# A change to a kernel

A Trainium2 kernel in raw Bass. Each change is traced through the code before it is run; then its result is given, and at the end why.

## The inputs

The reference program's inputs, by name, type and shape:

~~~text
L0_attn_x: float32 [2, 2048, 256]
L0_attn_cos: float32 [512, 128]
L0_attn_sin: float32 [512, 128]
L0_attn_Wq: float32 [256, 1024]
L0_attn_Wk: float32 [256, 3072]
L0_attn_Wv: float32 [256, 3072]
L0_attn_Wb: float32 [256, 24]
L0_attn_Wa: float32 [256, 8]
L0_attn_A_log: float32 [8]
L0_attn_dt_bias: float32 [8]
L0_attn_conv_q: float32 [1024, 4]
L0_attn_conv_k: float32 [3072, 4]
L0_attn_conv_v: float32 [3072, 4]
L0_attn_Wg: float32 [256, 1024]
L0_attn_rms_weight: float32 [128]
L0_attn_Wo: float32 [1024, 256]
L0_ffn_gate_w: float32 [8, 256]
L0_ffn_gate_b: float32 [8]
L0_ffn_up_w: float32 [8, 816, 256]
L0_ffn_up_b: float32 [8, 816]
L0_ffn_gp_w: float32 [8, 816, 256]
L0_ffn_gp_b: float32 [8, 816]
L0_ffn_down_w: float32 [8, 256, 816]
L0_ffn_down_b: float32 [8, 256]
~~~

## The kernel

This version passes the check below. Parts that the changes do not touch are left out, as marked.

~~~python
from contextlib import ExitStack
import numpy as np
import concourse.bass as bass
from concourse import mybir
F32 = mybir.dt.float32
F16 = mybir.dt.float16
BF16 = mybir.dt.bfloat16
U16 = mybir.dt.uint16
U32 = mybir.dt.uint32
I32 = mybir.dt.int32
ALU = mybir.AluOpType
ACT = mybir.ActivationFunctionType
AX = mybir.AxisListType
P = 128
B, T, D = 2, 2048, 256
KT = D // P
H, NH, DH = 8, 3, 128
TAPS = 4
CH = 32
UN = 8
TB = CH * UN
NTB = T // TB
NIT = B * H * NTB
XW = T + TAPS
PW = TB + TAPS - 1
NTILE = 2 * NH + 2
NCONV = NTILE - 1
HC = NTILE * DH
LEVELS = 7
E, F = 8, 816
FT = -(-F // P)
FP = FT * P
NTT = B * T // P
NB = B * T // 512
QUARTER = KT * FP // 4
NPIECE = 12 * E
# ... lines 37 to 42 stand in the diff
R_KQ = 4
R_V = 2
R_ROWS = 4
R_INV = 4
R_GATE = 4
R_SQ = 1
R_LEV = 1
R_W = 3
R_RAW = 2
R_PACC = 2
R_O = 2
STAGES = 8
WR = 3
MASKED = -30000.0
EPS_K, EPS_RMS, EPS_LN = 1e-6, 1e-5, 1e-5
def constants():
    p = np.arange(P)
    j, t = p // CH, p % CH
    o = 4 * t + j
    before = (o[:, None] < o[None, :]) & (j[:, None] < NH)
# ... lines 63 to 67 left out
        later, earlier = o[:, None], o[None, :]
# ... lines 69 to 76 left out
    c = np.concatenate([ident, neg, later_t, upto_t, ones, same, (p[:, None] < p[None, :]).astype(np.float32),
                        np.broadcast_to(row.astype(np.float32), (P, row.size))], 1)
# ... lines 79 to 81 left out
def half(t, l, later):
# ... lines 83 to 91 left out
def at_least(eng, sem, value):
    if isinstance(value, int) and value <= 0:
        return
    eng.wait_ge(sem, value)
def build(nc, x_t, x_rows, w_all, w_z, conv_w, a_log, dt_bias, rms_w, w_o, consts, masks,
          gate_w, gate_b, up_w, up_b, gp_w, gp_b, down_w, down_b, out):
    x_slots = nc.dram_tensor("x_slots", (E * B * T, D), F32).ap()
    y_slots = nc.dram_tensor("y_slots", (NSLOT * TS, D), F32).ap()
# ... lines 100 to 102 left out
    w_dram = nc.dram_tensor("w_parts_scratch", (H, P, 2 * KT * HC), U16).ap()
    ctx = ExitStack()
    with ctx:
        def sem(name):
            return ctx.enter_context(nc.semaphore(name))
        attention_scope = ExitStack()
        scope = attention_scope
        def sb(name, shape, dt):
            return scope.enter_context(nc.sbuf_tensor(name, shape, dt))
        bank = [ctx.enter_context(nc.psum_tensor(f"bank{i}", [P, 512], F32)) for i in range(8)]
# ... lines 113 to 115 left out
        conv_sb = sb("conv_sb", [P, H, NCONV, TAPS], F32)
# ... lines 117 to 125 left out
        no_rows = sb("no_rows", [P, 2 * D], F32)
        with ExitStack() as setup_scope:
# ... lines 128 to 136 left out
            beta = sb("beta", [P, B * H, T // CH], F32)
            g_full = sb("g_full", [P, B * H, T // CH], F32)
            work_a = sb("work_a", [P, B * H, T // CH], F32)
            work_b = sb("work_b", [P, B * H, T // CH], F32)
            g_hi = sb("g_hi", [P, B * H, T // CH], BF16)
            alog_sb = sb("alog_sb", [96, H], F32)
            dt_sb = sb("dt_sb", [96, H], F32)
            consts_in, x_in, z_in, small_in, x_split_a, x_split_b = map(
                sem, ("consts_in", "x_in", "z_in", "small_in", "x_highs", "x_lows"))
# ... lines 146 to 152 left out
            with nc.Block() as block:
                @block.sync
                def _(sp):
                    sp.dma_start(x_stage[:].rearrange("p a b c -> p (a b c)"), x_t).then_inc(x_in, 16)
# ... lines 157 to 169 left out
                    for h in range(H):
                        sp.wait_ge(w_low, h + 1)
                        sp.dma_start(w_dram[h], w_pair[h % WR][:].rearrange("p a b c -> p (a b c)")).then_inc(w_stored[h % WR], 16)
                        if h + WR < H:
                            load_head(h + WR)
                    for i in range(WR):
                        sp.wait_ge(w_stored[i], 16 * len(range(i, H, WR)))
                    sp.wait_ge(x_stored, 16)
                @block.gpsimd
                def _(pool):
                    for h in range(H):
                        pool.wait_ge(w_high, h + 1)
                        nc.gpsimd.tensor_tensor(w_pair[h % WR][:, 1].bitcast(BF16), w_stage[:, h % WR],
                                                w_pair[h % WR][:, 0].bitcast(F16), ALU.subtract).then_inc(w_low, 1)
                @block.scalar
                def _(act):
                    def weight_high(h):
# ... lines 187 to 189 left out
                        nc.scalar.activation(w_pair[h % WR][:, 0].bitcast(F16), w_stage[:, h % WR], ACT.Copy).then_inc(w_high, 1)
                    act.wait_ge(z_in, 16)
                    nc.scalar.activation(wz_parts[:, 0].bitcast(F16), wz_stage[:], ACT.Copy).then_inc(wz_high, 1)
                    act.wait_ge(x_in, 16)
                    for k in range(KT):
                        nc.scalar.activation(x_parts[:, 0, k].bitcast(F16), x_stage[:, k], ACT.Copy).then_inc(x_split_a, 1)
                    act.wait_ge(small_in, 64)
                    nc.scalar.activation(alog_sb[:], alog_sb[:], ACT.Exp).then_inc(ac, 1)
                    nc.scalar.activation(neg_rms[:], rms_raw[:], ACT.Copy, scale=-1.0)
# ... lines 199 to 201 left out
                    nc.scalar.activation(beta[0:96], work_a[0:96], ACT.Exp).then_inc(ac, 1)
# ... lines 203 to 206 left out
                    nc.scalar.activation(work_a[0:96], work_a[0:96], ACT.Exp, scale=-1.0).then_inc(ac, 1)
# ... lines 208 to 210 left out
                    for i in range(6):
                        act.wait_ge(cum_done, i + 1)
                        kind, half = i // 2, i % 2
# ... lines 214 to 219 left out
                def _(pe):
                    pe.wait_ge(x_split_b, KT)
                    pe.wait_ge(wz_low, 1)
                    for i in range(NB):
                        b, c0 = i // (NB // B), TAPS - 1 + (i % (NB // B)) * 512
                        first = True
                        for k in range(KT):
                            for wp, xp in ((0, 0), (0, 1), (1, 0)):
# ... lines 228 to 231 left out
                                first = False
# ... lines 233 to 235 left out
                    for i in range(6):
                        kind, half = i // 2, i % 2
                        w = (laterb, uptob, onesb)[kind]
                        rhs = g_parts[0:96, half * (NIT // 2):(half + 1) * (NIT // 2), :].rearrange("p a b -> p (a b)")
                        nc.tensor.matmul(bank[i][:], w[0:96, :], rhs, start=True, stop=True).then_inc(cum_done, 1)
                @block.vector
                def _(dve):
                    v = nc.vector
                    dve.wait_ge(wz_high, 1)
                    v.tensor_tensor(wz_parts[:, 1].bitcast(BF16), wz_stage[:], wz_parts[:, 0].bitcast(F16),
                                    ALU.subtract).then_inc(wz_low, 1)
                    for k in range(KT):
                        dve.wait_ge(x_split_a, k + 1)
                        v.tensor_tensor(x_parts[:, 1, k].bitcast(BF16), x_stage[:, k], x_parts[:, 0, k].bitcast(F16),
                                        ALU.subtract).then_inc(x_split_b, 1)
# ... lines 251 to 260 left out
                    for i in range(NB):
                        dve.wait_ge(zp_done, i + 1)
                        v.tensor_copy(z_t[:, i * 512:(i + 1) * 512], bank[i][0:32, :]).then_inc(zt_done, 1)
# ... lines 264 to 274 left out
                    v.tensor_scalar(beta[0:96], beta[0:96], 1.0, None, ALU.add).then_inc(dv, 1)
# ... lines 276 to 288 left out
                    v.tensor_tensor(work_a[0:96], work_a[0:96], work_b[0:96], ALU.add).then_inc(dv, 1)
# ... lines 290 to 296 left out
                    v.tensor_scalar(g_full[0:96], g_full[0:96], -1.0, None, ALU.mult).then_inc(dv, 1)
# ... lines 298 to 304 left out
                    v.tensor_tensor(gf[0:96], gf[0:96], gh[0:96], ALU.subtract).then_inc(dv, 1)
# ... lines 306 to 309 left out
                    v.tensor_tensor(gp[64:96], gf[64:96], gh[64:96], ALU.subtract).then_inc(dv, 1)
# ... lines 311 to 314 left out
                    v.tensor_scalar(tables[:, :, 2, :], tables[:, :, 2, :], -1.0, None, ALU.mult).then_inc(dv, 1)
                    dve.wait_ge(dv, 13)
                    v.memset(tables[:, ::NTB, 2:4, 0:1], 0.0)
        with ExitStack() as loop_scope:
# ... lines 319 to 343 left out
            first = [sb(f"first{g}", [P, 4, P], F16) for g in range(2)]
# ... lines 345 to 376 left out
            class Count:
                def __init__(self, name, order):
                    self.sem, self.order, self.places = sem(name), order, [key for key, _ in order]
                def upto(self, key, n):
                    place = self.places.index(key)
                    slot = n + self.order[place][1]
                    return 1 + sum(min(max(slot - s + (i < place), 0), NIT) for i, (_, s) in enumerate(self.order))
            def done(eng, count, key, n, *more):
                if n >= 0:
                    eng.wait_ge(count.sem, count.upto(max((key,) + more, key=lambda k: count.upto(k, NIT // 2)), n))
# ... lines 387 to 487 left out
            with nc.Block() as block:
# ... lines 489 to 545 left out
                def _(pe):
                    mm = nc.tensor.matmul
                    @at_stage
                    def project(c, k):
# ... lines 550 to 557 left out
                        first = True
                        for kt in range(KT):
                            for wp, xp in ((0, 0), (0, 1), (1, 0)):
# ... lines 561 to 564 left out
                                first = False
# ... lines 566 to 783 left out
                def _(act):
# ... lines 785 to 855 left out
                    def keep_w(c, k):
                        done(act, sol_made, c, k.n)
                        a(w_sol[k.i % R_W][:, c], chain(k), ACT.Copy).then_inc(sol_kept.sem, 1)
# ... lines 859 to 870 left out
                    def var_root(k):
                        act.wait_ge(var_ln_made, k.n + 1)
                        at_least(act, scaled, k.n)
                        a(rstd[:], ln_v[:], ACT.Exp, scale=-0.5).then_inc(rstd_made, 1)
# ... lines 875 to 938 left out
                def _(dve):
# ... lines 940 to 953 left out
                    def tap(c, i, k):
                        at = CHANNELS.index(c)
# ... lines 956 to 960 left out
                        v.scalar_tensor_tensor(acc, bank[at % 2][:, i:i + TB], conv_sb[:, k.h, c, i:i + 1], acc, ALU.mult,
                                               ALU.add).then_inc(tap_step.sem if i < TAPS - 1 else tapped.sem, 1)
                    @at_stage
                    def small_sq(k):
                        done(dve, rows_made, "norms", k.n)
                        v.tensor_scalar(k_sq[k.i % 2][0:96], ROWS[0:96, 0:UN], EPS_K, None, ALU.add).then_inc(rows_kept.sem, 1)
                    @at_stage
                    def small_r(k):
                        done(dve, rows_kept, "norms", k.n)
                        v.reciprocal(r2[k.i % 2][:], k_sq[k.i % 2][:]).then_inc(small_step.sem, 1)
                    @at_stage
                    def small_c(k):
                        done(dve, small_step, "reciprocal", k.n)
                        v.tensor_tensor(c_n[k.i % 2][:], r2[k.i % 2][:], tables[:, k.place, 0, :], ALU.mult)
                        v.tensor_tensor(c_k[k.i % 2][:], r2[k.i % 2][:], tables[:, k.place, 1, :], ALU.mult).then_inc(small_step.sem, 1)
# ... lines 976 to 988 left out
                    def first_level(g, k):
                        done(dve, high_made, g, k.n)
                        v.tensor_tensor(half(first[g][:], 0, 1), half(n_high[k.i % 2][g][:], 0, 1),
                                        half(mask4(0), 0, 1), ALU.mult).then_inc(first_made.sem, 1)
# ... lines 993 to 1013 left out
                    def keep_fix(g, k):
                        done(dve, x_made, ("fix", g), k.n)
                        v.scalar_tensor_tensor(inv_t[k.i % R_INV][:, 4 * g:4 * g + 4].rearrange("p a b -> p (a b)"),
                                               invt[k.i % R_LEV][g][:].rearrange("p a b -> p (a b)"), 2.0, LEVX[:],
                                               ALU.mult, ALU.add).then_inc(x_kept.sem, 1)
                    @at_stage
                    def right_side(c, k):
# ... lines 1021 to 1023 left out
                        v.scalar_tensor_tensor(rhs[k.i % 2][:], chain(k), tables[:, k.place, 2, c:c + 1],
                                               v_rows[k.i % R_ROWS][:, c], ALU.mult, ALU.add).then_inc(rhs_made.sem, 1)
# ... lines 1026 to 1032 left out
                    def sum_squares(k):
# ... lines 1034 to 1036 left out
                        v.scalar_tensor_tensor(v_sum[:], o_sum[:], 1.0 / (EPS_RMS * DH * DH), ROWS[:, 0:2], ALU.mult, ALU.add)\
                            .then_inc(rows_kept.sem, 1)
                    @at_stage
                    def gated_outputs(k):
# ... lines 1041 to 1043 left out
                        v.scalar_tensor_tensor(y_buf[k.i % 2][:], ROWS[:, 0:TB], neg_rms[:, 0:1], gate[k.i % R_GATE][:],
                                               ALU.mult, ALU.mult).then_inc(rows_kept.sem, 1)
# ... lines 1046 to 1109 left out
                def _(pool):
                    tt = nc.gpsimd.tensor_tensor
                    @at_stage
                    def g_rows(k):
                        done(pool, tt_made, "decays", k.n - 1)
                        tt(g_upto[:], g_parts[0:96, k.place, :, None].broadcast_to([96, UN, CH]),
                           uptob[0:96, None, 0:CH].broadcast_to([96, UN, CH]), ALU.mult).then_inc(g_made, 1)
                    @at_stage
                    def spread_decay(g, k):
                        done(pool, tt_kept, "decays", k.n)
                        done(pool, rows_kept, ("gram", g), k.n - 1)
                        tt(decay[:, 4 * g:4 * g + 4], decay_tok[:, 4 * g:4 * g + 4, None, :].broadcast_to([P, 4, 4, CH]),
                           cst[:, C_SAME].rearrange("p (o a b) -> p o a b", o=1, a=4).broadcast_to([P, 4, 4, CH]), ALU.add)\
                            .then_inc(spread.sem, 1)
                    @at_stage
                    def square(k):
# ... lines 1126 to 1128 left out
                        tt(squares[k.i % R_SQ][:], keys, keys, ALU.mult).then_inc(squared, 1)
                    @at_stage
                    def square_q(k):
# ... lines 1132 to 1134 left out
                        tt(q_sq[k.i % R_GATE][:], queries, queries, ALU.mult).then_inc(q_squared, 1)
                    @at_stage
                    def tap(c, i, k):
                        acc, src = pool_acc[turn_of(c, k, ON_POOL, R_PACC)][:], raw_in[turn_of(c, k, ON_POOL, R_RAW)][:, i:i + TB]
                        if i == 0:
                            done(pool, silu_done, *before(c, k, ON_POOL, R_PACC))
                            done(pool, raw_kept, c, k.n)
                            nc.gpsimd.tensor_scalar(acc, src, conv_sb[:, k.h, c, 0:1], None, ALU.mult).then_inc(pool_step.sem, 1)
                            return
                        at = TAPS * len(ON_POOL) * k.n + TAPS * ON_POOL.index(c) + i
                        done(pool, pool_step, (c, i - 1), k.n)
                        nc.gpsimd.tensor_scalar(tap_now[:], src, conv_sb[:, k.h, c, i:i + 1], None, ALU.mult).then_inc(scaled_tap, 1)
                        pool.wait_ge(scaled_tap, at - at // TAPS)
                        tt(acc, tap_now[:], acc, ALU.add).then_inc(pool_step.sem if i < TAPS - 1 else pool_tapped.sem, 1)
                    @at_stage
                    def minus_one(g, k):
                        done(pool, rows_kept, ("gram", g), k.n)
                        tt(n_t[g][:], n_t[g][:], cst[:, C_ID, None, :].broadcast_to([P, 4, P]), ALU.subtract)\
                            .then_inc(minus_made.sem, 1)
                    @at_stage
                    def low(g, k):
                        done(pool, high_made, g, k.n)
                        done(pool, tt_made, ("residual", g), k.n - 1)
                        tt(n_low[g][:], n_t[g][:], n_high[k.i % 2][g][:], ALU.subtract).then_inc(low_made.sem, 1)
                    @at_stage
                    def scale_outputs(k):
                        pool.wait_ge(rstd_made, k.n + 1)
                        done(pool, rows_made, "outputs", k.n - 1)
                        tt(o_norm[:], o_rows[k.i % R_O][:], rstd[:, :, None].broadcast_to([P, 2, P]), ALU.mult).then_inc(scaled, 1)
                    @at_stage
                    def piece(k):
                        e, c = k.tb, k.i % (B * H) - 1
# ... lines 1167 to 1175 left out
                        tt(e_pair[i][:, 1].bitcast(BF16), e_raw[i][:], e_pair[i][:, 0].bitcast(F16), ALU.subtract).then_inc(e_low, 1)
# ... lines 1177 to 1182 left out
                        square(k[0])
                        g_rows(k[0])
                        spread_decay(0, k[0])
                        spread_decay(1, k[0])
                        minus_one(0, k[0])
                        minus_one(1, k[0])
                        tap(6, 0, k[0])
                        tap(6, 1, k[0])
                        low(0, k[0])
                        square_q(k[1])
                    run_bodies(body)
        attention_scope.close()
        experts(nc, ctx, bank, y_dram, e_dram, x_slots, y_slots, x_rows, w_o, consts, gate_w, gate_b, up_w, up_b, gp_w, gp_b,
                down_w, down_b, out)
def experts(nc, ctx, bank, y_dram, e_dram, x_slots, y_slots, x_rows, w_o, consts, gate_w, gate_b, up_w, up_b, gp_w, gp_b,
            down_w, down_b, out):
    def sem(name):
# ... lines 1200 to 1210 stand in the diff
    mv = sb("mv", [P, NTT, 2], F32)
    sd = sb("sd", [P, NTT], F32)
    rs = sb("rs", [P, NTT], F32)
    eps_ln = sb("eps_ln", [P, 1], F32)
    idf = sb("idf", [P, P], F32)
    gw = sb("gw", [P, KT, E], F32)
    gb = sb("gb", [P, E], F32)
    rank = sb("rank", [P, R_END], F32)
    beforeb = sb("beforeb", [P, P], BF16)
    onesb2 = sb("onesb2", [P, P], BF16)
    logits = sb("logits", [P, NTT, E], F32)
    prob = sb("prob", [P, GRP, E], F32)
    tmp = sb("tmp", [P, GRP, E], F32)
    zmax = sb("zmax", [P, GRP], F32)
    zsum = sb("zsum", [P, GRP], F32)
    top = sb("top", [P, GRP, 8], F32)
    topi = sb("topi", [P, GRP, 8], U32)
    topf = sb("topf", [P, GRP, 8], F32)
    idx = sb("idx", [P, E], F32)
    sel = sb("sel", [P, 2, GRP, E], F32)
    either = sb("either", [P, GRP, E], BF16)
    ranks = sb("ranks", [P, GRP, E], F32)
    slot_f = sb("slot_f", [P, 2, NTT], F32)
    slot = sb("slot", [P, 2, NTT], U32)
    share = sb("share", [P, 2, NTT], F32)
    base = [sb(f"base{i}", [P, E], F32) for i in range(2)]
    counts = sb("counts", [P, E], F32)
    over = sb("over", [P, E, 16], F32)
    tiles = sb("tiles", [P, E], F32)
    upto_e = sb("upto_e", [P, E, E], F32)
    ends = sb("ends", [P, E], F32)
    passed = sb("passed", [P, NSLOT, E], F32)
    skipped = sb("skipped", [P, NSLOT, E], F32)
    tile_e = sb("tile_e", [P, NSLOT], F32)
    tile_s = sb("tile_s", [P, NSLOT], F32)
    tile_r = sb("tile_r", [P, NSLOT], F32)
    plan = sb("plan", [1, 2, NSLOT], I32)
    starts = sb("starts", [P, E], F32)
    shift = sb("shift", [P, E], F32)
    jump = sb("jump", [P, E], F32)
    jumps = sb("jumps", [P, 2 * NTT, E - 1], F32)
# ... lines 1252 to 1258 stand in the diff
    sd_made = sem("sd_made")
    consts_b = sem("consts_b")
    rt, exped, r_top, ranked, slotted, scattered, based, planned = map(sem, (
        "route_step", "route_exp", "route_top", "ranked", "slotted", "scattered", "based", "planned"))
    RSTEPS = 17
    with nc.Block() as block:
        @block.sync
        def _(sp):
            for dst, src in ((wo[:].rearrange("p a b -> p (a b)"), w_o), (idf[:], consts[:, 0:P]),
                             (gw[:].rearrange("p a b -> p (a b)"), gate_w), (gb[:], gate_b),
                             (rank[:], consts[:, 6 * P:6 * P + R_END])):
# ... lines 1270 to 1281 stand in the diff
            nc.gpsimd.iota(topi[:, 0, :], pattern=[[1, E]], base=0, channel_multiplier=0).then_inc(idx_set, 1)
            pool.wait_ge(idx_set, 2)
# ... lines 1284 to 1290 stand in the diff
                            in_=x2[:, i], in_offset=None).then_inc(scattered, 16)
            pool.wait_ge(scattered, 16 * 2 * NTT)
        @block.scalar
        def _(act):
            act.wait_ge(idx_set, 2)
# ... lines 1296 to 1364 stand in the diff
            v = nc.vector
            def scale_rows(i):
                dve.wait_ge(sd_made, i + 1)
                v.reciprocal(rs[:, i:i + 1], sd[:, i:i + 1]).then_inc(rs_made, 1)
# ... lines 1369 to 1419 stand in the diff
            dve.wait_ge(idx_set, 3)
# ... lines 1421 to 1439 stand in the diff
            v.tensor_tensor(counts[:], base[NG % 2][:], rank[:, R_BASE:R_BASE + E], ALU.subtract).then_inc(planned, 1)
            dve.wait_ge(planned, 1)
            v.tensor_tensor(over[:], counts[:, :, None].broadcast_to([P, E, 16]),
                            rank[:, None, R_STEP:R_STEP + 16].broadcast_to([P, E, 16]), ALU.is_gt).then_inc(planned, 1)
            dve.wait_ge(planned, 2)
            v.tensor_reduce(tiles[:], over[:], AX.X, ALU.add).then_inc(planned, 1)
            dve.wait_ge(planned, 3)
            v.tensor_tensor(upto_e[:], rank[:, R_TRI:R_TRI + E * E].rearrange("p (a b) -> p a b", a=E),
                            tiles[:, None, :].broadcast_to([P, E, E]), ALU.mult).then_inc(planned, 1)
            dve.wait_ge(planned, 4)
            v.tensor_reduce(ends[:], upto_e[:], AX.X, ALU.add).then_inc(planned, 1)
            dve.wait_ge(planned, 5)
            v.tensor_tensor(passed[:], rank[:, R_TILE:R_TILE + NSLOT, None].broadcast_to([P, NSLOT, E]),
                            ends[:, None, :].broadcast_to([P, NSLOT, E]), ALU.is_ge).then_inc(planned, 1)
            dve.wait_ge(planned, 6)
            v.tensor_reduce(tile_e[:], passed[:], AX.X, ALU.add).then_inc(planned, 1)
            v.tensor_tensor(skipped[:], passed[:], tiles[:, None, :].broadcast_to([P, NSLOT, E]), ALU.mult).then_inc(planned, 1)
            dve.wait_ge(planned, 8)
            v.tensor_reduce(tile_s[:], skipped[:], AX.X, ALU.add).then_inc(planned, 1)
            v.tensor_scalar(tile_e[:], tile_e[:], float(E - 1), None, ALU.min).then_inc(planned, 1)
            dve.wait_ge(planned, 10)
            v.tensor_tensor(tile_s[:], rank[:, R_TILE:R_TILE + NSLOT], tile_s[:], ALU.subtract).then_inc(planned, 1)
            v.tensor_scalar(tile_r[:], tile_e[:], float(B * T), None, ALU.mult).then_inc(planned, 1)
            dve.wait_ge(planned, 12)
            v.scalar_tensor_tensor(tile_r[:], tile_s[:], float(TS), tile_r[:], ALU.mult, ALU.add).then_inc(planned, 1)
# ... lines 1465 to 1471 left out
    rows = [sb(f"rows{i}", [P, NS, D], F32) for i in range(2)]
# ... lines 1473 to 1478 left out
    y_sb = [sb(f"y_sb{i}", [P, NS, D], F32) for i in range(2)]
    w_in = [[sem(f"ew_in{k}_{i}") for i in range(2)] for k in range(3)]
    b_in = [sem("bias_in0"), sem("bias_in1")]
    x_in = [sem("rows_in0"), sem("rows_in1")]
# ... lines 1483 to 1491 left out
    with nc.Block() as block:
        @block.sync
        def _(sp):
            def load_rows(j):
# ... lines 1496 to 1498 left out
                sp.dma_start(rows[j % 2][:], x_slots[bass.ds(row, TS), :].rearrange("(s p) d -> p s d", p=P))\
                    .then_inc(x_in[j % 2], 16)
            for j in range(NSLOT):
# ... lines 1502 to 1511 left out
                for k in range(3):
                    if j >= 2:
                        if k == 0:
                            sp.wait_ge(gates, FT * (j - 1))
                        elif k == 2:
# ... lines 1517 to 1520 left out
        def _(pe):
            mm = nc.tensor.matmul
            def turn(j):
                pe.wait_ge(x_in[j % 2], 16 * (j // 2 + 1))
                if j:
                    pe.wait_ge(x_lo, j)
                for s in range(NS):
                    for k in range(KT):
                        last = nc.tensor.transpose(bank[6][:, k * TS + s * P:k * TS + (s + 1) * P],
                                                   rows[j % 2][:, s, k * P:(k + 1) * P], idf[:])
                last.then_inc(x_turned, 1)
            def up_gate(j):
                x = xp[j % 2]
                pe.wait_ge(x_lo, j + 1)
                for f in range(FT):
# ... lines 1536 to 1538 left out
                    for k in range(2):
# ... lines 1540 to 1542 left out
                        dst = bank[n % 4][:, k * TS:(k + 1) * TS]
                        for kt in range(KT):
                            cols = slice(kt * FP + f * P, kt * FP + (f + 1) * P)
                            hi, lo = w[:, 0, cols].bitcast(F16), w[:, 1, cols].bitcast(BF16)
                            mm(dst, hi, x[:, 0, kt].bitcast(F16), start=(kt == 0), stop=False)
                            mm(dst, hi, x[:, 1, kt].bitcast(BF16), start=False, stop=False)
                            last = mm(dst, lo, x[:, 0, kt].bitcast(F16), start=False, stop=(kt == KT - 1))
# ... lines 1550 to 1552 left out
            def down(j):
# ... lines 1554 to 1560 left out
                for s in range(NS):
                    dst = bank[5][:, s * D:(s + 1) * D]
                    for f in range(FT):
                        hi, lo = w[:, 0, f * D:(f + 1) * D].bitcast(F16), w[:, 1, f * D:(f + 1) * D].bitcast(BF16)
                        h, hl = h_hi[j % 2][:, f, s * P:(s + 1) * P], h_lo[j % 2][:, f, s * P:(s + 1) * P]
                        mm(dst, h, hi, start=(f == 0), stop=False)
                        mm(dst, h, lo, start=False, stop=False)
                        last = mm(dst, hl, hi, start=False, stop=(f == FT - 1))
# ... lines 1569 to 1577 left out
        def _(act):
            a = nc.scalar.activation
            def split_rows(j):
# ... lines 1581 to 1583 left out
                a(xp[j % 2][:, 0].bitcast(F16), bank[6][:].rearrange("p (k t) -> p k t", k=KT), ACT.Copy).then_inc(x_hi, 1)
            def silu(j, p):
# ... lines 1586 to 1595 left out
                a(h_hi[j % 2][0:rows_, 2 * p:2 * p + n], h_sb[p % 2][0:rows_, 0:n], ACT.Copy).then_inc(h_high, 1)
            def keep_y(j):
# ... lines 1598 to 1600 left out
                a(y_sb[j % 2][:], bank[5][:].rearrange("p (s d) -> p s d", s=NS), ACT.Copy).then_inc(y_kept, 1)
# ... lines 1602 to 1627 left out
        def _(dve):
# ... lines 1629 to 1636 left out
            def split_rows(j):
                dve.wait_ge(x_hi, j + 1)
                v.tensor_tensor(xp[j % 2][:, 1].bitcast(BF16), bank[6][:].rearrange("p (k t) -> p k t", k=KT),
                                xp[j % 2][:, 0].bitcast(F16), ALU.subtract).then_inc(x_lo, 1)
            def low(j, p):
                rows_, n = pair(p)
                dve.wait_ge(h_high, HALF * j + p + 1)
                v.tensor_tensor(h_lo[j % 2][0:rows_, 2 * p:2 * p + n], h_sb[p % 2][0:rows_, 0:n],
                                h_hi[j % 2][0:rows_, 2 * p:2 * p + n], ALU.subtract).then_inc(h_low, 1)
            split_rows(0)
            split_rows(1)
            def y_rows():
                flat = slot_f[:].rearrange("p c t -> p (c t)")
                v.tensor_tensor(starts[:], ends[:], tiles[:], ALU.subtract).then_inc(y_step, 1)
                v.tensor_tensor(jumps[:], flat[:, :, None].broadcast_to([P, 2 * NTT, E - 1]),
                                rank[:, None, R_BASE + 1:R_BASE + E].broadcast_to([P, 2 * NTT, E - 1]), ALU.is_ge).then_inc(y_step, 1)
# ... lines 1653 to 1656 left out
                v.tensor_tensor(jump[:, 1:E], shift[:, 1:E], shift[:, 0:E - 1], ALU.subtract).then_inc(y_step, 1)
# ... lines 1658 to 1661 left out
                v.tensor_reduce(moved[:], jumps[:], AX.X, ALU.add).then_inc(y_step, 1)
                dve.wait_ge(y_step, 6)
                v.tensor_tensor(moved[:], moved[:], flat, ALU.add).then_inc(y_step, 1)
                dve.wait_ge(y_step, 7)
                v.tensor_copy(y_row[:].rearrange("p c t -> p (c t)"), moved[:])
            for j in range(NSLOT):
# ... lines 1668 to 1670 left out
                for f in range(FT):
# ... lines 1672 to 1675 left out
                    v.scalar_tensor_tensor(prod[p % 2][0:height(f), f % 2],
                                           bank[n % 4][0:height(f), TS:2 * TS],
                                           bias[j % 2][0:height(f), 1, f:f + 1], u_sb[p % 2][0:height(f), f % 2],
                                           ALU.add, ALU.mult).then_inc(prods, 1)
# ... lines 1680 to 1693 left out
    with nc.Block() as block:
# ... lines 1695 to 1704 left out
        def _(sp):
# ... lines 1706 to 1708 left out
            for i in range(2):
                sp.wait_ge(f_out[i], 16 * (NTT // 2))
# ... lines 1711 to 1716 left out
        def _(dve):
            v = nc.vector
            def scale_rows(i):
                dve.wait_ge(f_sd, i + 1)
                v.reciprocal(rs[:, i:i + 1], sd[:, i:i + 1]).then_inc(f_rs, 1)
                dve.wait_ge(f_rs, i + 1)
                if i >= 2:
                    dve.wait_ge(f_out[i % 2], 16 * (i // 2))
                v.tensor_scalar(o_buf[i % 2][:], x2[:, i], mv[:, i, 0:1], rs[:, i:i + 1], ALU.subtract, ALU.mult)\
                    .then_inc(f_made, 1)
            for i in range(NTT):
                dve.wait_ge(y_got[i % YR], 32 * (i // YR + 1))
                v.scalar_tensor_tensor(x2[:, i], y_one[i % YR][:], share[:, 0, i:i + 1], x2[:, i], ALU.mult, ALU.add).then_inc(f_one, 1)
                dve.wait_ge(f_one, i + 1)
                v.scalar_tensor_tensor(x2[:, i], y_two[i % YR][:], share[:, 1, i:i + 1], x2[:, i], ALU.mult, ALU.add).then_inc(f_two, 1)
# ... lines 1732 to 1784 left out
~~~

## The check

Each version is built for the chip and then run in the instruction-level simulator with its race detector on. The run must end, and the outputs must be finite and agree with the reference within bounds. A version can fail by a data race, a semaphore race, a deadlock, NaN or inf, wrong values, a read of memory that it has not written, or a refusal by the build. The simulator fills memory that was never written with NaN and refuses most reads of bytes that still belong to an earlier tile.

## Change 1, to the kernel above

~~~diff
--- before.py
+++ after.py
@@ -37,6 +37,8 @@
 TS = 256
 NSLOT = (2 * B * T + E * (TS - 1)) // TS
 GRP = 8
+GROUPS = ((0, 8), (8, 8), (16, 8), (24, 4), (28, 4))
+ROW_BUFS = 4
 CHANNELS = (1, 2, 3, 0, 4, 5, 6, 7)
 ON_POOL = (6,)
 ON_DVE = tuple(c for c in CHANNELS[:7] if c not in ON_POOL)
@@ -1200,11 +1202,12 @@
         return ctx.enter_context(nc.semaphore(name))
     def sb(name, shape, dt):
         return ctx.enter_context(nc.sbuf_tensor(name, shape, dt))
-    NG = NTT // GRP
+    NG = len(GROUPS)
+    PROJ = (bank[0], bank[1], bank[4])
     wo = sb("wo", [P, H, D], F32)
     x2 = sb("x2", [P, NTT, D], F32)
-    y_in = [sb(f"y_in{i}", [P, H, P], F32) for i in range(2)]
-    x_in_b = [sb(f"x_in{i}", [P, D], F32) for i in range(2)]
+    y_in = [sb(f"y_in{i}", [P, H, P], F32) for i in range(ROW_BUFS)]
+    x_in_b = [sb(f"x_in{i}", [P, D], F32) for i in range(ROW_BUFS)]
     xr = [sb(f"xr{i}", [P, D], F32) for i in range(2)]
     x2t = [sb(f"x2t{i}", [P, KT, P], F32) for i in range(2)]
     stats = sb("stats", [P, 6], F32)
@@ -1252,7 +1255,7 @@
     moved = sb("moved", [P, 2 * NTT], F32)
     y_row = sb("y_row", [P, 2, NTT], U32)
     b_small = sem("b_small")
-    y_ld = [sem("y_ld0"), sem("y_ld1")]
+    y_ld = [sem(f"y_ld{i}") for i in range(ROW_BUFS)]
     (outp, added, st_made, ag_made, rs_made, x2_made, x2_turn, x2t_kept, logit, logit_kept) = map(sem, (
         "outp", "added", "st_made", "ag_made", "rs_made", "x2_made", "x2_turn", "x2t_kept", "logit", "logit_kept"))
     idx_set = sem("idx_set")
@@ -1270,12 +1273,12 @@
                 sp.dma_start(dst, src).then_inc(b_small, 16)
             yv = y_dram.rearrange("(t b h) p c -> b t p h c", b=B, h=H)
             for i in range(NTT):
-                b, tb, half = i // (NTT // B), (i % (NTT // B)) // 2, i % 2
-                if i >= 2:
-                    sp.wait_ge(outp, i - 1)
-                    sp.wait_ge(added, i - 1)
-                sp.dma_start(y_in[i % 2][:], yv[b, tb, :, :, half * P:(half + 1) * P]).then_inc(y_ld[i % 2], 16)
-                sp.dma_start(x_in_b[i % 2][:], x_rows[i * P:(i + 1) * P, :]).then_inc(y_ld[i % 2], 16)
+                b, tb, half, r = i // (NTT // B), (i % (NTT // B)) // 2, i % 2, i % ROW_BUFS
+                if i >= ROW_BUFS:
+                    sp.wait_ge(outp, i - ROW_BUFS + 1)
+                    sp.wait_ge(added, i - ROW_BUFS + 1)
+                sp.dma_start(y_in[r][:], yv[b, tb, :, :, half * P:(half + 1) * P]).then_inc(y_ld[r], 16)
+                sp.dma_start(x_in_b[r][:], x_rows[i * P:(i + 1) * P, :]).then_inc(y_ld[r], 16)
         @block.gpsimd
         def _(pool):
             nc.gpsimd.memset(eps_ln[:], EPS_LN).then_inc(idx_set, 1)
@@ -1284,7 +1287,7 @@
             nc.gpsimd.tensor_copy(idx[:], topi[:, 0, :]).then_inc(idx_set, 1)
             for g in range(NG):
                 pool.wait_ge(slotted, g + 1)
-                for i in range(g * GRP, (g + 1) * GRP):
+                for i in range(GROUPS[g][0], sum(GROUPS[g])):
                     for c in range(2):
                         nc.gpsimd.indirect_dma_start(
                             out=x_slots, out_offset=bass.IndirectOffsetOnAxis(ap=slot[:, c, i:i + 1], axis=0),
@@ -1296,69 +1299,81 @@
             def deviation(i):
                 act.wait_ge(ag_made, i + 1)
                 nc.scalar.activation(sd[:, i:i + 1], mv[:, i, 1:2], ACT.Sqrt, bias=eps_ln[:, 0:1]).then_inc(sd_made, 1)
-            def probabilities(g):
-                act.wait_ge(rt, RSTEPS * g + 3)
-                nc.scalar.activation(prob[:], tmp[:], ACT.Exp).then_inc(exped, 1)
-            deviation(0)
-            for i in range(NTT):
-                if i + 1 < NTT:
-                    deviation(i + 1)
+            def keep_turned(i):
                 act.wait_ge(x2_turn, i + 1)
                 if i >= 2:
                     act.wait_ge(logit, i - 1)
                 nc.scalar.activation(x2t[i % 2][:].rearrange("p a b -> p (a b)"), bank[2 + i % 2][:, 0:D], ACT.Copy).then_inc(x2t_kept, 1)
+            def keep_logits(i):
                 act.wait_ge(logit, i + 1)
-                nc.scalar.activation(logits[:, i], bank[4 + i % 2][:, 0:E], ACT.Copy).then_inc(logit_kept, 1)
-                if i % GRP == 1 and i > GRP:
-                    probabilities(i // GRP - 1)
+                nc.scalar.activation(logits[:, i], bank[5][:, (i % 2) * E:(i % 2 + 1) * E], ACT.Copy).then_inc(logit_kept, 1)
+            def probabilities(g):
+                n = GROUPS[g][1]
+                act.wait_ge(rt, RSTEPS * g + 3)
+                nc.scalar.activation(prob[:, 0:n], tmp[:, 0:n], ACT.Exp).then_inc(exped, 1)
+            for i in range(NTT):
+                deviation(i)
+                keep_turned(i)
+                if i:
+                    keep_logits(i - 1)
+                for g, (first, n) in enumerate(GROUPS):
+                    if i == first + n + 1:
+                        probabilities(g)
+            keep_logits(NTT - 1)
             probabilities(NG - 1)
         @block.tensor
         def _(pe):
             mm = nc.tensor.matmul
             def project(i):
-                pe.wait_ge(y_ld[i % 2], 32 * (i // 2 + 1))
+                pe.wait_ge(y_ld[i % ROW_BUFS], 32 * (i // ROW_BUFS + 1))
                 if i == 0:
                     pe.wait_ge(b_small, 80)
-                if i >= 2:
-                    pe.wait_ge(added, i - 1)
+                if i >= 3:
+                    pe.wait_ge(added, i - 2)
                 for h in range(H):
-                    last = mm(bank[i % 2][:, 0:D], y_in[i % 2][:, h], wo[:, h], start=(h == 0), stop=(h == H - 1))
+                    last = mm(PROJ[i % 3][:, 0:D], y_in[i % ROW_BUFS][:, h], wo[:, h], start=(h == 0), stop=(h == H - 1))
                 last.then_inc(outp, 1)
-            def route(i):
+            def turn_row(i):
                 pe.wait_ge(x2_made, i + 1)
                 if i >= 2:
                     pe.wait_ge(x2t_kept, i - 1)
                 for k in range(KT):
                     last = nc.tensor.transpose(bank[2 + i % 2][:, k * P:(k + 1) * P], x2[:, i, k * P:(k + 1) * P], idf[:])
                 last.then_inc(x2_turn, 1)
+            def score(i):
                 pe.wait_ge(x2t_kept, i + 1)
                 if i >= 2:
                     pe.wait_ge(logit_kept, i - 1)
                 for k in range(KT):
-                    last = mm(bank[4 + i % 2][:, 0:E], x2t[i % 2][:, k], gw[:, k], start=(k == 0), stop=(k == KT - 1))
+                    last = mm(bank[5][:, (i % 2) * E:(i % 2 + 1) * E], x2t[i % 2][:, k], gw[:, k], start=(k == 0), stop=(k == KT - 1))
                 last.then_inc(logit, 1)
             def count(g):
+                n = GROUPS[g][1]
                 pe.wait_ge(consts_b, 2)
                 pe.wait_ge(rt, RSTEPS * g + 12)
                 if g:
                     pe.wait_ge(based, g)
                     pe.wait_ge(slotted, g)
-                flat = either[:].rearrange("p a b -> p (a b)")
-                mm(bank[6][:, 0:GRP * E], beforeb[:], flat, start=True, stop=False)
-                for t in range(GRP - 1):
-                    n = GRP - 1 - t
-                    mm(bank[6][:, (t + 1) * E:GRP * E], onesb2[:], either[:, t, None, :].broadcast_to([P, n, E]),
-                       start=False, stop=(t == GRP - 2))
-                for t in range(GRP):
-                    last = mm(bank[7][:, 0:E], onesb2[:], either[:, t], start=(t == 0), stop=(t == GRP - 1))
+                flat = either[:, 0:n].rearrange("p a b -> p (a b)")
+                mm(bank[6][:, 0:n * E], beforeb[:], flat, start=True, stop=False)
+                for t in range(n - 1):
+                    m = n - 1 - t
+                    mm(bank[6][:, (t + 1) * E:n * E], onesb2[:], either[:, t, None, :].broadcast_to([P, m, E]),
+                       start=False, stop=(t == n - 2))
+                for t in range(n):
+                    last = mm(bank[7][:, 0:E], onesb2[:], either[:, t], start=(t == 0), stop=(t == n - 1))
                 last.then_inc(ranked, 1)
             project(0)
             for i in range(NTT):
                 if i + 1 < NTT:
                     project(i + 1)
-                route(i)
-                if i % GRP == 2 and i > GRP:
-                    count(i // GRP - 1)
+                turn_row(i)
+                if i:
+                    score(i - 1)
+                for g, (first, n) in enumerate(GROUPS):
+                    if i == first + n + 2:
+                        count(g)
+            score(NTT - 1)
             count(NG - 1)
         @block.vector
         def _(dve):
@@ -1369,51 +1384,55 @@
                 dve.wait_ge(rs_made, i + 1)
                 v.tensor_scalar(x2[:, i], xr[i % 2][:], mv[:, i, 0:1], rs[:, i:i + 1], ALU.subtract, ALU.mult)\
                     .then_inc(x2_made, 1)
+            def step(g, ins, value):
+                ins.then_inc(rt, 1)
+                dve.wait_ge(rt, RSTEPS * g + value)
+            def shares(g):
+                first, n = GROUPS[g]
+                lg = logits[:, first:first + n]
+                dve.wait_ge(logit_kept, first + n)
+                step(g, v.tensor_tensor(lg, lg, gb[:, None, :].broadcast_to([P, n, E]), ALU.add), 1)
+                step(g, v.tensor_reduce(zmax[:, 0:n], lg, AX.X, ALU.max), 2)
+                step(g, v.tensor_tensor(tmp[:, 0:n], lg, zmax[:, 0:n, None].broadcast_to([P, n, E]), ALU.subtract), 3)
+                dve.wait_ge(exped, g + 1)
+                step(g, v.tensor_reduce(zsum[:, 0:n], prob[:, 0:n], AX.X, ALU.add), 4)
+                step(g, v.reciprocal(zsum[:, 0:n], zsum[:, 0:n]), 5)
+                step(g, v.tensor_tensor(prob[:, 0:n], prob[:, 0:n], zsum[:, 0:n, None].broadcast_to([P, n, E]), ALU.mult), 6)
+                for i in range(n):
+                    v.max(top[:, i], prob[:, i]).then_inc(r_top, 1)
             def pick(g):
-                def step(ins, value):
-                    ins.then_inc(rt, 1)
-                    dve.wait_ge(rt, RSTEPS * g + value)
-                lg = logits[:, g * GRP:(g + 1) * GRP]
-                dve.wait_ge(logit_kept, (g + 1) * GRP)
-                step(v.tensor_tensor(lg, lg, gb[:, None, :].broadcast_to([P, GRP, E]), ALU.add), 1)
-                step(v.tensor_reduce(zmax[:], lg, AX.X, ALU.max), 2)
-                step(v.tensor_tensor(tmp[:], lg, zmax[:, :, None].broadcast_to([P, GRP, E]), ALU.subtract), 3)
-                dve.wait_ge(exped, g + 1)
-                step(v.tensor_reduce(zsum[:], prob[:], AX.X, ALU.add), 4)
-                step(v.reciprocal(zsum[:], zsum[:]), 5)
-                step(v.tensor_tensor(prob[:], prob[:], zsum[:, :, None].broadcast_to([P, GRP, E]), ALU.mult), 6)
-                for i in range(GRP):
-                    v.max(top[:, i], prob[:, i]).then_inc(r_top, 1)
-                dve.wait_ge(r_top, 2 * GRP * g + GRP)
-                for i in range(GRP):
+                first, n = GROUPS[g]
+                dve.wait_ge(r_top, 2 * first + n)
+                for i in range(n):
                     v.max_index(topi[:, i], top[:, i], prob[:, i]).then_inc(r_top, 1)
-                dve.wait_ge(r_top, 2 * GRP * (g + 1))
-                step(v.tensor_copy(topf[:], topi[:]), 7)
-                ib = idx[:, None, :].broadcast_to([P, GRP, E])
-                sh = share[:, :, g * GRP:(g + 1) * GRP]
+                dve.wait_ge(r_top, 2 * (first + n))
+                step(g, v.tensor_copy(topf[:, 0:n], topi[:, 0:n]), 7)
+                ib = idx[:, None, :].broadcast_to([P, n, E])
+                sh = share[:, :, first:first + n]
                 if g:
                     dve.wait_ge(ranked, g)
-                v.tensor_tensor(sel[:, 0], ib, topf[:, :, 0:1].broadcast_to([P, GRP, E]), ALU.is_equal).then_inc(rt, 1)
-                v.tensor_tensor(sel[:, 1], ib, topf[:, :, 1:2].broadcast_to([P, GRP, E]), ALU.is_equal).then_inc(rt, 1)
-                step(v.tensor_tensor(zsum[:], top[:, :, 0], top[:, :, 1], ALU.add), 10)
-                v.tensor_scalar(zsum[:], zsum[:], 1e-20, None, ALU.add).then_inc(rt, 1)
-                step(v.tensor_tensor(either[:], sel[:, 0], sel[:, 1], ALU.add), 12)
-                step(v.reciprocal(zsum[:], zsum[:]), 13)
-                v.tensor_tensor(sh, top[:, :, 0:2].rearrange("p t c -> p c t"),
-                                zsum[:, None, :].broadcast_to([P, 2, GRP]), ALU.mult).then_inc(rt, 1)
+                v.tensor_tensor(sel[:, 0, 0:n], ib, topf[:, 0:n, 0:1].broadcast_to([P, n, E]), ALU.is_equal).then_inc(rt, 1)
+                v.tensor_tensor(sel[:, 1, 0:n], ib, topf[:, 0:n, 1:2].broadcast_to([P, n, E]), ALU.is_equal).then_inc(rt, 1)
+                step(g, v.tensor_tensor(zsum[:, 0:n], top[:, 0:n, 0], top[:, 0:n, 1], ALU.add), 10)
+                v.tensor_scalar(zsum[:, 0:n], zsum[:, 0:n], 1e-20, None, ALU.add).then_inc(rt, 1)
+                step(g, v.tensor_tensor(either[:, 0:n], sel[:, 0, 0:n], sel[:, 1, 0:n], ALU.add), 12)
+                step(g, v.reciprocal(zsum[:, 0:n], zsum[:, 0:n]), 13)
+                v.tensor_tensor(sh, top[:, 0:n, 0:2].rearrange("p t c -> p c t"),
+                                zsum[:, None, 0:n].broadcast_to([P, 2, n]), ALU.mult).then_inc(rt, 1)
             def place(g):
+                first, n = GROUPS[g]
                 dve.wait_ge(ranked, g + 1)
                 dve.wait_ge(rt, RSTEPS * g + 14)
                 at = base[g % 2]
-                v.tensor_tensor(ranks[:], bank[6][:, 0:GRP * E].rearrange("p (t e) -> p t e", e=E),
-                                at[:, None, :].broadcast_to([P, GRP, E]), ALU.add).then_inc(rt, 1)
+                v.tensor_tensor(ranks[:, 0:n], bank[6][:, 0:n * E].rearrange("p (t e) -> p t e", e=E),
+                                at[:, None, :].broadcast_to([P, n, E]), ALU.add).then_inc(rt, 1)
                 v.tensor_tensor(base[1 - g % 2][:], at[:], bank[7][:, 0:E], ALU.add).then_inc(based, 1)
                 dve.wait_ge(rt, RSTEPS * g + 15)
-                v.tensor_tensor(sel[:], sel[:], ranks[:, None].broadcast_to([P, 2, GRP, E]), ALU.mult).then_inc(rt, 1)
+                v.tensor_tensor(sel[:, :, 0:n], sel[:, :, 0:n], ranks[:, None, 0:n].broadcast_to([P, 2, n, E]), ALU.mult).then_inc(rt, 1)
                 dve.wait_ge(rt, RSTEPS * g + 16)
-                v.tensor_reduce(slot_f[:, :, g * GRP:(g + 1) * GRP], sel[:], AX.X, ALU.add).then_inc(rt, 1)
+                v.tensor_reduce(slot_f[:, :, first:first + n], sel[:, :, 0:n], AX.X, ALU.add).then_inc(rt, 1)
                 dve.wait_ge(rt, RSTEPS * g + 17)
-                v.tensor_copy(slot[:, :, g * GRP:(g + 1) * GRP], slot_f[:, :, g * GRP:(g + 1) * GRP]).then_inc(slotted, 1)
+                v.tensor_copy(slot[:, :, first:first + n], slot_f[:, :, first:first + n]).then_inc(slotted, 1)
             dve.wait_ge(b_small, 80)
             v.tensor_copy(beforeb[:], rank[:, R_BEFORE:R_BEFORE + P]).then_inc(consts_b, 1)
             v.memset(onesb2[:], 1.0).then_inc(consts_b, 1)
@@ -1421,19 +1440,21 @@
             v.tensor_copy(base[0][:], rank[:, R_BASE:R_BASE + E])
             for i in range(NTT):
                 dve.wait_ge(outp, i + 1)
-                dve.wait_ge(y_ld[i % 2], 32 * (i // 2 + 1))
-                v.tensor_tensor(xr[i % 2][:], bank[i % 2][:, 0:D], x_in_b[i % 2][:], ALU.add).then_inc(added, 1)
+                dve.wait_ge(y_ld[i % ROW_BUFS], 32 * (i // ROW_BUFS + 1))
+                v.tensor_tensor(xr[i % 2][:], PROJ[i % 3][:, 0:D], x_in_b[i % ROW_BUFS][:], ALU.add).then_inc(added, 1)
                 dve.wait_ge(added, i + 1)
                 v.bn_stats(stats[:], xr[i % 2][:]).then_inc(st_made, 1)
                 dve.wait_ge(st_made, i + 1)
                 v.bn_aggr(mv[:, i], stats[:]).then_inc(ag_made, 1)
-                if i:
-                    scale_rows(i - 1)
-                if i % GRP == 2 and i > GRP:
-                    pick(i // GRP - 1)
-                if i % GRP == 4 and i > GRP:
-                    place(i // GRP - 1)
-            scale_rows(NTT - 1)
+                scale_rows(i)
+                for g, (first, n) in enumerate(GROUPS):
+                    if i == first + n + 1:
+                        shares(g)
+                    elif i == first + n + 2:
+                        pick(g)
+                    elif i == first + n + 3:
+                        place(g)
+            shares(NG - 1)
             pick(NG - 1)
             place(NG - 1)
             dve.wait_ge(based, NG)
~~~

### Trace

1. Hunks in order.
 - Constants: `GROUPS` of sizes 8, 8, 8, 4, 4 and `ROW_BUFS = 4`.
 - Buffers: `NG` becomes 5, `PROJ` is banks 0, 1, 4, and `y_in` and `x_in_b` have four slots.
 - Semaphores: `y_ld` has four entries.
 - Sync loads: slot `r = i % 4`, waiting on `outp` and `added`.
 - Pool scatter: tile range taken from `GROUPS`.
 - Scalar: `deviation`, `keep_turned`, `keep_logits(i - 1)`, with logits read from halves of bank 5.
 - Tensor: `project` on three banks, `turn_row(i)`, `score(i - 1)` into bank 5, `count` by group size.
 - Vector: `pick` split into `shares` and `pick`, everything cut to `0:n`.
 - Vector loop: `scale_rows(i)` moves into its own trip, with a new tail.

2. Group arithmetic. NTT = 2*2048/128 = 32, and 8+8+8+4+4 = 32. `first + n` is 8, 16, 24, 28, 32. `shares` runs at trips 9, 17, 25, 29, `pick` at 10, 18, 26, 30, `place` at 11, 19, 27, 31, and group 4 runs in the tail. `place(3)` at trip 31 precedes `shares(4)`, so the 17 `rt` steps of each group stay contiguous: 6 in `shares`, 7 to 14 in `pick`, 15 to 17 in `place`. `r_top` has `2 * first` before a group, which matches `2 * first + n`.

3. Final base. `place(4)` writes `base[1 - 4 % 2]`, which is base[1], and the plan reads `base[NG % 2]`, also base[1]. The parity agrees.

4. Are the row slots reloaded early? Load 4 waits `outp >= 1` and `added >= 1`, so project(0) and the add of tile 0 are done with slot 0. Load 31 waits for 28, which covers tile 27 in slot 3. The consumers wait `32 * (i // ROW_BUFS + 1)`: tile 0 needs 32, tile 4 needs 64, tile 31 needs 256. That is the full count of both DMAs, and the next pair is issued only after both readers have passed. Intermediate values are never relied on.

5. Projection banks. project(3) rewrites bank 0 after `added >= 1`, and project(31) rewrites bank 1 after `added >= 29`, tile 28 being its previous user. Logits no longer use bank 4, so bank 4 is free for tile 2, 5 and so on.

6. Can the new order deadlock? In trip 9 the Vector engine adds, aggregates and waits `sd_made >= 10`. Scalar's `deviation(9)` follows `keep_logits(7)` of trip 8, whose score(7) follows `turn_row(8)`, needing `x2_made >= 9` from Vector trip 8. `shares(0)` then waits `exped >= 1`. Scalar trip 9 needs `turn_row(9)`, whose `x2_made >= 10` precedes `shares`. PE's `count(0)` sits after score(9) in trip 10, and project(11) was issued before it, so Vector trip 11 can begin. At the end, score(31) comes before `count(4)`, and `probabilities(4)` comes after `keep_logits(31)`. No cycle appears.

7. Shared tables. `prob` for g+1 is written after `rt >= 17(g+1)+3`, beyond every reader of group g. `either` is rewritten only after `dve.wait_ge(ranked, g)`. `count` waits `based` and `slotted`, so banks 6 and 7 have been read. For n = 4, the loop `range(n - 1)` stops at t = 2, which equals `n - 2`. The three-free-dimension views, such as `sel[:, :, 0:n]`, resemble the pool's `[P, 4, 4, CH]` broadcast. `x2t` is protected by `logit >= i - 1`, and banks 2 and 3 by `x2t_kept >= i - 1`.

8. Does scaling inside trip i read a stale `mv` or `rs`? `sd_made` follows Scalar's wait on `ag_made`, which follows `bn_aggr(i)`; `rs` is covered by `rs_made`. Both operands are ready.

9. Are the two halves of bank 5 separated in time? `score(i)` writes columns `(i % 2) * E`, and `keep_logits(i - 1)` reads the other eight columns of the same bank on all partitions. The explicit wait is `pe.wait_ge(logit_kept, i - 1)`, which covers only `keep_logits(i - 2)`. The Trainium skill's PSUM page says two engines on one bank and quadrant collide even at disjoint columns, so the guard must be by bank.

10. Middle trip: score(15) is issued in PE trip 16 after `turn_row(16)`. That waits `x2_made >= 17`, hence `sd_made >= 17`, hence `deviation(16)`, which Scalar runs after `keep_logits(14)` of trip 15. The Scalar queue is strict FIFO by the same page, so the reader of the other half is behind. The suspicion closes for scores 1 to 30.

11. Last trip: score(31) has no `turn_row(32)` before it. PE trip 31 issues `turn_row(31)`, `score(30)`, then the tail `score(NTT - 1)`. Its waits are `x2t_kept >= 32` and `logit_kept >= 30`. The first is met by `keep_turned(31)`, and the second by `keep_logits(29)` in Scalar trip 30. `keep_logits(30)` comes after `keep_turned(31)` in Scalar trip 31 and needs only `logit >= 31`, from score(30). Nothing orders it with score(31).

12. Timing there: score(30) can finish while Scalar is still copying 256 columns in `keep_turned(31)`. When that copy ends, PE is released into bank 5 columns 8:16 while Scalar starts reading bank 5 columns 0:8. The overlap is likely as well as permitted. The former `bank[4 + i % 2]` kept these accesses in different banks.

13. Values there: score(31)'s start clears the bank's written-bits, not its data, and score(30)'s group is already complete. Without a bank check the numbers would survive, so what breaks is the exclusion between engines.

14. Space: the extra slots add 2*4096 + 2*1024 = 10240 bytes per partition. The total cannot be formed from the printed lines.

15. Weighing: the control flow, counts and group slices hold. The one fault found is the PE write of score(31) against the Scalar read of `keep_logits(30)` in bank 5, unordered on every schedule and likely to overlap. The forecast is a PSUM bank conflict counted as a data race; the remaining doubt is whether disjoint columns of one bank are reported.

Verdict before the run: it fails with a data race (chance of passing: 36 in 100).

### Result

The version failed with a data race.

~~~text
PsumBankConflict: PSUM bank conflict (core 0): Activation READ(bank5) and the earlier PE WRITE(bank5) both use PSUM bank 5, partitions 0-31, and nothing orders them: the earlier instruction is PE instruction #37102 and engine Activation is only synchronized with PE instructions through #37100.
Prior Instruction I-100481 :  PE Matmult out=[dt.float32@bank5_set+8:[[512, 128], [1, 8]]] in=[dt.float32@gw_set+8:[[16, 128], [1, 8]], dt.float32@x2t1_set+128:[[256, 128], [1, 128]]] start_tensor_calc=False stop_tensor_calc=True tile_size=(128, 128) tile_position=(0, 0)  update:S[logit]++1
Current Instruction I-99835 : ACT Activation wait:S[logit]>=31 out=[dt.float32@logits_set+240:[[256, 128], [1, 8]]] in=[dt.float32@bank5_set:[[512, 128], [1, 8]], 0, 1, 0] func=ActivationFunctionType.Copy  update:S[logit_kept]++1
~~~

## Trying a fix

Steps 9 and 11 found this: PE #37102, bank5+8 columns, is score(31); the Activation wait `S[logit]>=31` belongs to `keep_logits(30)`, which knows PE only through #37100. The repair tried here makes `score(i)` wait for `keep_logits(i - 1)`, the last reader of the shared bank, hence count i.

~~~diff
--- before.py
+++ after.py
@@ -1343,6 +1343,6 @@
             def score(i):
                 pe.wait_ge(x2t_kept, i + 1)
-                if i >= 2:
-                    pe.wait_ge(logit_kept, i - 1)
+                if i:
+                    pe.wait_ge(logit_kept, i)
                 for k in range(KT):
                     last = mm(bank[5][:, (i % 2) * E:(i % 2 + 1) * E], x2t[i % 2][:, k], gw[:, k], start=(k == 0), stop=(k == KT - 1))
~~~

For score(31) the wait becomes 32 - 1 = 31, so `keep_logits(30)` has left bank 5 first. No cycle arises: `keep_logits(i - 1)` needs only `score(i - 1)` and follows `keep_turned(i)`, whose `turn_row(i)` PE issues earlier. Earlier scores already had this order. No space or increment changes. The remaining risk is a second fault in the tail, in the tables of group 4, hidden so far. Chance of passing: 90 in 100.

The patched version passed the check.

The run confirms that waiting for `logit_kept >= i` lets this version pass; it was not run on a chip. The patch cures the fault. Scores 1 to 30 already had this order, so in effect the new wait adds an order only for `score(31)`, which can no longer overlap `keep_logits(30)`. The five groups, the row slots and the shared bank 5 stay. The printed lines show no second place with this slip.

## Why change 1 failed

The deciding rule comes from the Trainium skill's PSUM page and is the one that the check applies: two engines are kept apart by bank and quadrant, even at disjoint columns. Before the change `bank[4 + i % 2]` put neighbouring logits in different banks, so a wait that covered only the same parity was enough. On a chip, an actual overlap would raise `PSUM_COLLISION` and mostly corrupt the read; that was not run.

The trace in hindsight. The forecast was right. Step 11 decided it, naming the exact pair in the message; step 10 correctly cleared scores 1 to 30.

Step 13 needs a limit for the chip: "Without a bank check the numbers would survive". By the skill's PSUM page, colliding reads mostly return wrong data, even at disjoint columns; the values are safe only if the accesses do not overlap in time.

The message settles the doubt in step 15: disjoint columns of one bank are reported. The patched version keeps the five groups, slot counts and loop order, so the doubts closed in steps 2 to 8 do not fail this check, nor does the space left open in step 14. Step 7 accepted the sliced views by resemblance to the pool's broadcast.

To carry over. When double buffers are packed into halves of one PSUM bank on the same 32-partition quadrant, check that each write by one engine and the read of the other half by another engine are ordered, one way or the other, and check the drained last trip, where an ordering that came through the next iteration's work is gone.
